# First full version of the language-model tower: embedding gather, LSTM recurrence, pattern feed-forward and three-stage top-k tail, in raw engine blocks with hand-placed semaphores

A Trainium2 kernel in raw Bass, reviewed for correctness before it was run.

## The reference

~~~python
import numpy as np
import jax
import jax.numpy as jnp
def _softmax(x, axis=-1):
    return jax.nn.softmax(x, axis=axis)
def _gelu(x):
    return jax.nn.gelu(x, approximate=True)
def _silu(x):
    return jax.nn.silu(x)
def _sigmoid(x):
    return jax.nn.sigmoid(x)
def _layernorm(x, axis=-1, eps=1e-05):
    m = jnp.mean(x, axis=axis, keepdims=True)
    v = jnp.var(x, axis=axis, keepdims=True)
    return (x - m) / jnp.sqrt(v + eps)
def _scatter_add(tgt, idx, src, axis=0):
    return tgt.at[idx].add(src)
def _segment_sum(src, seg, n):
    return jax.ops.segment_sum(src, seg, n)
kernel_name = 'mk_lm_tower_d1_tok_ids1024_r4_537f68'
def setup_inputs(seed: int=0):
    np.random.seed(seed)
    _w = jnp.asarray
    def _rec_inputs():
        import jax
        import jax.numpy as jnp
        _rk = jax.random.key(seed)
        x = jax.random.randint(jax.random.fold_in(_rk, 1), (32, 128), 0, 12564, jnp.int32)
        return x
    x = _rec_inputs()
    def _L0_tok_setup():
        import jax, jax.numpy as jnp
        import numpy as np
        NUM_EMBEDDINGS = 50257
        EMBEDDING_DIM = 256
        key = jax.random.key(seed)
        k_x, k_w = jax.random.split(key)
        x = jax.random.randint(k_x, (8, 512), 0, NUM_EMBEDDINGS, dtype=jnp.int32)
        w = jax.random.normal(k_w, (NUM_EMBEDDINGS, EMBEDDING_DIM), dtype=jnp.float32)
        return {'x': x, 'w': w}
    _L0_tok_all = _L0_tok_setup()
    _L0_tok_in = {k: v for k, v in _L0_tok_all.items() if k in ('w',)}
    del _L0_tok_all
    def _L0_attn_setup():
        import jax, jax.numpy as jnp
        import numpy as np
        import math
        INPUT_SIZE = 256
        HIDDEN = 256
        SEQ_LEN = 64
        BATCH = 128
        def _lstm(input_seq, w, u, bias):
            H = u.shape[0]
            B = input_seq.shape[1]
            x_proj = jnp.einsum('sbi,ih->sbh', input_seq, w) + bias
            def step(carry, xp_t):
                h_prev, c_prev = carry
                g = xp_t + h_prev @ u
                gates = jax.nn.sigmoid(g[:, :3 * H])
                c_cand = jnp.tanh(g[:, 3 * H:])
                ig, fg, og = (gates[:, :H], gates[:, H:2 * H], gates[:, 2 * H:])
                c = fg * c_prev + ig * c_cand
                h = og * jnp.tanh(c)
                return ((h, c), h)
            init = (jnp.zeros((B, H), dtype=input_seq.dtype), jnp.zeros((B, H), dtype=input_seq.dtype))
            _, hs = jax.lax.scan(step, init, x_proj)
            return hs
        key = jax.random.key(seed)
        k1, k2, k3, k4 = jax.random.split(key, 4)
        stddev = 1.0 / math.sqrt(HIDDEN)
        input_seq = jax.random.normal(k1, (SEQ_LEN, BATCH, INPUT_SIZE), dtype=jnp.float32)
        w = jax.random.uniform(k2, (INPUT_SIZE, 4 * HIDDEN), minval=-stddev, maxval=stddev, dtype=jnp.float32)
        u = jax.random.uniform(k3, (HIDDEN, 4 * HIDDEN), minval=-stddev, maxval=stddev, dtype=jnp.float32)
        bias = jax.random.uniform(k4, (4 * HIDDEN,), minval=-stddev, maxval=stddev, dtype=jnp.float32)
        return {'input_seq': input_seq, 'w': w, 'u': u, 'bias': bias}
    _L0_attn_all = _L0_attn_setup()
    _L0_attn_in = {k: v for k, v in _L0_attn_all.items() if k in ('w', 'u', 'bias')}
    del _L0_attn_all
    def _L0_ffn_setup():
        import jax, jax.numpy as jnp
        import numpy as np
        def gelu(x):
            return jax.nn.gelu(x, approximate=False)
        key = jax.random.key(seed)
        ks = jax.random.split(key, 6)
        B, S, d_model = (4, 512, 256)
        n_input, n_process, n_output, d_pv = (2048, 1024, 2048, 128)
        s = 0.02
        return {'x': jax.random.normal(ks[0], (B, S, d_model), jnp.float32), 'input_patterns': jax.random.normal(ks[1], (n_input, d_model), jnp.float32) * s, 'process_input_weights': jax.random.normal(ks[2], (n_process, n_input), jnp.float32) * s, 'process_values': jax.random.normal(ks[3], (n_process, d_pv), jnp.float32) * s, 'output_input_weights': jax.random.normal(ks[4], (n_output, d_pv), jnp.float32) * s, 'output_patterns': jax.random.normal(ks[5], (n_output, d_model), jnp.float32) * s}
    _L0_ffn_all = _L0_ffn_setup()
    _L0_ffn_in = {k: v for k, v in _L0_ffn_all.items() if k in ('input_patterns', 'process_input_weights', 'process_values', 'output_input_weights', 'output_patterns')}
    del _L0_ffn_all
    return {'x': x, 'L0_tok_w': _L0_tok_in['w'], 'L0_attn_w': _L0_attn_in['w'], 'L0_attn_u': _L0_attn_in['u'], 'L0_attn_bias': _L0_attn_in['bias'], 'L0_ffn_input_patterns': _L0_ffn_in['input_patterns'], 'L0_ffn_process_input_weights': _L0_ffn_in['process_input_weights'], 'L0_ffn_process_values': _L0_ffn_in['process_values'], 'L0_ffn_output_input_weights': _L0_ffn_in['output_input_weights'], 'L0_ffn_output_patterns': _L0_ffn_in['output_patterns']}
def reference(x, L0_tok_w, L0_attn_w, L0_attn_u, L0_attn_bias, L0_ffn_input_patterns, L0_ffn_process_input_weights, L0_ffn_process_values, L0_ffn_output_input_weights, L0_ffn_output_patterns):
    import jax
    import jax.numpy as jnp
    def _L0_tok_ref(x, w):
        import jax, jax.numpy as jnp
        import numpy as np
        NUM_EMBEDDINGS = 50257
        EMBEDDING_DIM = 256
        return jnp.take(w, x, axis=0)
    def _L0_attn_ref(input_seq, w, u, bias):
        import jax, jax.numpy as jnp
        import numpy as np
        import math
        INPUT_SIZE = 256
        HIDDEN = 256
        SEQ_LEN = 64
        BATCH = 128
        def _lstm(input_seq, w, u, bias):
            H = u.shape[0]
            B = input_seq.shape[1]
            x_proj = jnp.einsum('sbi,ih->sbh', input_seq, w) + bias
            def step(carry, xp_t):
                h_prev, c_prev = carry
                g = xp_t + h_prev @ u
                gates = jax.nn.sigmoid(g[:, :3 * H])
                c_cand = jnp.tanh(g[:, 3 * H:])
                ig, fg, og = (gates[:, :H], gates[:, H:2 * H], gates[:, 2 * H:])
                c = fg * c_prev + ig * c_cand
                h = og * jnp.tanh(c)
                return ((h, c), h)
            init = (jnp.zeros((B, H), dtype=input_seq.dtype), jnp.zeros((B, H), dtype=input_seq.dtype))
            _, hs = jax.lax.scan(step, init, x_proj)
            return hs
        return _lstm(input_seq, w, u, bias)
    def _L0_ffn_ref(x, input_patterns, process_input_weights, process_values, output_input_weights, output_patterns):
        import jax, jax.numpy as jnp
        import numpy as np
        def gelu(x):
            return jax.nn.gelu(x, approximate=False)
        B, S, d_model = x.shape
        n_input = input_patterns.shape[0]
        n_process = process_input_weights.shape[0]
        n_output = output_input_weights.shape[0]
        k_input = max(n_input // 8, 64)
        k_process = max(n_process // 8, 32)
        k_output = max(n_output // 8, 64)
        input_acts = gelu(jnp.einsum('bsd,nd->bsn', x, input_patterns))
        input_acts_seq = input_acts.mean(axis=1)
        top_input_acts, top_input_idx = jax.lax.top_k(input_acts_seq, k_input)
        brow = jnp.arange(B)[:, None]
        input_repr = jnp.zeros((B, n_input), x.dtype).at[brow, top_input_idx].set(top_input_acts)
        process_acts = gelu(jnp.einsum('bn,pn->bp', input_repr, process_input_weights))
        top_process_acts, top_process_idx = jax.lax.top_k(process_acts, k_process)
        selected_process_values = process_values[top_process_idx]
        process_weights = jax.nn.softmax(top_process_acts, axis=-1)
        aggregated_value = jnp.einsum('bk,bkd->bd', process_weights, selected_process_values)
        output_acts_seq = gelu(jnp.einsum('bd,od->bo', aggregated_value, output_input_weights))
        top_output_acts, top_output_idx = jax.lax.top_k(output_acts_seq, k_output)
        selected_output_patterns = output_patterns[top_output_idx]
        out_per_seq = jnp.einsum('bk,bkm->bm', top_output_acts, selected_output_patterns)
        output = jnp.broadcast_to(out_per_seq[:, None, :], (B, S, d_model))
        return output
    h = _L0_tok_ref(x, L0_tok_w)
    h = h + _L0_attn_ref(_layernorm(h, axis=-1), L0_attn_w, L0_attn_u, L0_attn_bias)
    h = h + _L0_ffn_ref(_layernorm(h, axis=-1), L0_ffn_input_patterns, L0_ffn_process_input_weights, L0_ffn_process_values, L0_ffn_output_input_weights, L0_ffn_output_patterns)
    return h
_drawn_inputs = setup_inputs
def setup_inputs(seed=0):
    import zlib
    import numpy as np
    out = dict(_drawn_inputs(seed))
    spreads = {}
    factors = {'L0_attn_bias': 3.935,
     'L0_ffn_input_patterns': 8.0,
     'L0_ffn_process_input_weights': 8.0,
     'L0_ffn_process_values': 8.0,
     'L0_ffn_output_input_weights': 8.0,
     'L0_ffn_output_patterns': 8.0}
    for name, (base, spread) in spreads.items():
        noise = np.random.default_rng([zlib.crc32(name.encode()), seed]).standard_normal(out[name].shape)
        drawn = base * np.exp(spread * noise) if base else spread * noise
        out[name] = jnp.asarray(drawn.astype(out[name].dtype))
    for name, factor in factors.items():
        out[name] = (out[name] * factor).astype(out[name].dtype)
    return out
~~~

## The kernel

A first version; none has passed the check yet.

The kernel runs the whole tower in one launch. It gathers token rows, normalises them and runs the 32-step LSTM with matmuls split into high and low float32r parts. The pattern activations of the previous pair of rows are computed in the gaps of the recurrence. The reciprocal square root of each layer norm is moved to the Pool engine as a power, so that ScalarE keeps to tanh and gelu. A tail then finds each top-k threshold by a two-bit radix search, applies the masked products and adds one result row per sequence to the residual.

~~~python
from contextlib import ExitStack
import concourse.bass as bass
from concourse import mybir
F32 = mybir.dt.float32
F32R = mybir.dt.float32r
F16 = mybir.dt.float16
I32 = mybir.dt.int32
U32 = mybir.dt.uint32
ALU = mybir.AluOpType
ACT = mybir.ActivationFunctionType
AX_X = mybir.AxisListType.X
P = 128
EPS = 1e-5
def lm_tower(nc, x, tok_w, attn_w, attn_u, attn_bias, in_pat, proc_in_w, proc_val, out_in_w, out_pat, out):
    T, B = x.shape
    D = tok_w.shape[1]
    G4 = attn_w.shape[1]
    H = G4 // 4
    NI, NP = in_pat.shape[0], proc_in_w.shape[0]
    DV = proc_val.shape[1]
    NO = out_in_w.shape[0]
    K_IN, K_PROC, K_OUT = max(NI // 8, 64), max(NP // 8, 32), max(NO // 8, 64)
    KC = D // P
    NCH = NI // P
    PAIRS = T // 2
    Q = P // T
    NQ, PQ, OQ = NI // Q, NP // Q, NO // Q
    PT = NP // P
    GRP = NCH // 2
    STEP_GRP = GRP // 2
    FB = 4
    DIGITS = 16
    EARLY = 6
    assert B == P and H == D and KC == 2 and Q == 4 and NCH == PAIRS == 16 and PT == 8
    ctx = ExitStack()
    with ctx:
        def sb(name, shape, dt=F32, stack=ctx):
            return stack.enter_context(nc.sbuf_tensor(name, shape, dt))
        def sem(name):
            return ctx.enter_context(nc.semaphore(name))
        hx = sb("hx", [P, T, D])
        proc_wT = sb("proc_wT", [P, NCH, NP])
        sums = sb("sums", [P, 4, Q, T])
        ident = sb("ident", [P, P])
        same_row = sb("same_row", [P, P])
        same_row16 = sb("same_row16", [P, P], F16)
        same_rowr = sb("same_rowr", [P, T], F32R)
        before = sb("before", [P, P])
        before16 = sb("before16", [P, P], F16)
        digit_bits = sb("digit_bits", [P, DIGITS + 1, 4], U32)
        digit_unit = sb("digit_unit", [P, DIGITS])
        minus_half = sb("minus_half", [P, 2])
        idx_rows = sb("idx_rows", [T, P], I32)
        idx_f = sb("idx_f", [T, P])
        idx = sb("idx", [P, T], U32)
        with ExitStack() as early:
            w_hi = sb("w_hi", [P, KC, G4], F32R, early)
            w_lo = sb("w_lo", [P, KC, G4], F32R, early)
            u_hi = sb("u_hi", [P, KC, G4], F32R, early)
            u_lo = sb("u_lo", [P, KC, G4], F32R, early)
            bias_hl = sb("bias_hl", [P, G4], F32R, early)
            ones_r = sb("ones_r", [P, P], F32R, early)
            patT_hi = sb("patT_hi", [P, KC, NI], F32R, early)
            patT_lo = sb("patT_lo", [P, KC, NI], F32R, early)
            piw_nat = sb("piw_nat", [P, PT, P], F32, early)
            gelu_out = sb("gelu_out", [P, 2, 4, P], F32, early)
            t_if = sb("t_if", [P, 2 * H], F32, early)
            t_o = sb("t_o", [P, H], F32, early)
            t_g = sb("t_g", [P, H], F32, early)
            keep = sb("keep", [P, H], F32, early)
            gain = sb("gain", [P, H], F32, early)
            cell2 = sb("cell2", [P, H], F32, early)
            t_c = sb("t_c", [P, H], F32, early)
            h2 = sb("h2", [P, H], F32, early)
            xn = sb("xn", [P, D], F32, early)
            yn = sb("yn", [P, 2, D], F32, early)
            hT_hi = sb("hT_hi", [P, KC, P], F32R, early)
            hT_lo = sb("hT_lo", [P, KC, P], F32R, early)
            xT_hi = sb("xT_hi", [P, KC, P], F32R, early)
            xT_lo = sb("xT_lo", [P, KC, P], F32R, early)
            yT_hi = sb("yT_hi", [P, KC, 2, P], F32R, early)
            yT_lo = sb("yT_lo", [P, KC, 2, P], F32R, early)
            stats = sb("stats", [P, 2, 6], F32, early)
            mean_var = sb("mean_var", [P, 2, 2], F32, early)
            var_eps = sb("var_eps", [P, 2], F32, early)
            rstd = sb("rstd", [P, 2], F32, early)
        w_nat = proc_wT[:, 12:14, :]
        u_nat = proc_wT[:, 14:16, :]
        pat_nat = proc_wT[:, 8:12, :].rearrange("p a (b d) -> p (a b) d", d=D)
        bias_nat = proc_wT[:, 7, :]
        with ExitStack() as late:
            opat = sb("opat", [P, NO // P, D], F32, late)
            pval = sb("pval", [P, PT, DV + 1], F32, late)
            out_w_nat = sb("out_w_nat", [P, NO // P, DV], F32, late)
            out_wT = sb("out_wT", [P, NO], F32, late)
            vals = sb("vals", [P, NQ], F32, late)
            wv = sb("wv", [P, NQ], F32, late)
            hit = sb("hit", [P, NQ], F32, late)
            gt = sb("gt", [P, NQ], F32, late)
            eq = sb("eq", [P, NQ], F32, late)
            cum = sb("cum", [P, NQ], F32, late)
            masked = sb("masked", [P, NQ], F32, late)
            expd = sb("expd", [P, PQ], F32, late)
            selT = sb("selT", [P, NQ], F32, late)
            cnt = sb("cnt", [P, 4], F16, late)
            cand = sb("cand", [P, 4], U32, late)
            base = sb("base", [P, 1], U32, late)
            inc = sb("inc", [P, 1], U32, late)
            digit = sb("digit", [P, 1], F32, late)
            dhit = sb("dhit", [P, 3], F32, late)
            sign = sb("sign", [P, 4], F32, late)
            lim = sb("lim", [P, 1], F32, late)
            rmax = sb("rmax", [P, 1], F32, late)
            rmax_row = sb("rmax_row", [1, P], F32, late)
            rmax_all = sb("rmax_all", [1, P], F32, late)
            nmax = sb("nmax", [P, 1], F32, late)
            part = sb("part", [P, DV + 1], F32, late)
            rden = sb("rden", [P, T], F32, late)
            aggT = sb("aggT", [P, T], F32, late)
            res_hi = sb("res_hi", [P, D], F32R, late)
            res_lo = sb("res_lo", [P, D], F32R, late)
        bank = [ctx.enter_context(nc.psum_tensor(f"bank{n}", [P, 512], F32)) for n in range(8)]
        gates = bank[0:2]
        hT_ps = bank[2][:, 0:256].rearrange("p (k b) -> p k b", k=KC)
        xT_ps = bank[2][:, 256:512].rearrange("p (k b) -> p k b", k=KC)
        yT_ps = bank[3][:, :].rearrange("p (k s b) -> p k s b", k=KC, s=2)
        qT_ps = bank[3]
        ffn_ps = bank[4:8]
        idx_in, w_in, u_in, bias_in, pat_in, piw_in, tail_in = map(
            sem, ["idx_in", "w_in", "u_in", "bias_in", "pat_in", "piw_in", "tail_in"])
        gathered = [sem(f"gathered{t}") for t in range(EARLY)]
        gathered_rest = sem("gathered_rest")
        zeroed_c = sem("zeroed_c")
        zeroed, consts, idx_cast, idx_T, idx_done = map(sem, ["zeroed", "consts", "idx_cast", "idx_T", "idx_done"])
        bias_zero, w_split, u_split, bias_split, b_hi = map(
            sem, ["bias_zero", "w_split", "u_split", "bias_split", "b_hi"])
        w_his, u_his = map(sem, ["w_his", "u_his"])
        patT_done, patT_his, patT_los = map(sem, ["patT_done", "patT_his", "patT_los"])
        gates_if, gates_og = map(sem, ["gates_if", "gates_og"])
        tanh_if, tanh_g, tanh_o, tanh_c = map(sem, ["tanh_if", "tanh_g", "tanh_o", "tanh_c"])
        kept, gained, celled, h_done, h_added = map(sem, ["kept", "gained", "celled", "h_done", "h_added"])
        stat_done, aggr_done, eps_done, rstd_done = map(sem, ["stat_done", "aggr_done", "eps_done", "rstd_done"])
        xn_done, yn_done = map(sem, ["xn_done", "yn_done"])
        hT_done, hT_his, hT_los = map(sem, ["hT_done", "hT_his", "hT_los"])
        xT_done, xT_his, xT_los = map(sem, ["xT_done", "xT_his", "xT_los"])
        yT_done, yT_his, yT_los = map(sem, ["yT_done", "yT_his", "yT_los"])
        qT_done, qT_kept = map(sem, ["qT_done", "qT_kept"])
        ffn_done, gelu_done, summed = map(sem, ["ffn_done", "gelu_done", "summed"])
        vals_T, vals_in = map(sem, ["vals_T", "vals_in"])
        pe_tail, act_tail, dve_tail = map(sem, ["pe_tail", "act_tail", "dve_tail"])
        counted, totaled, stepped = map(sem, ["counted", "totaled", "stepped"])
        digited, inced, canded = map(sem, ["digited", "inced", "canded"])
        row_ps, row_added, stored = map(sem, ["row_ps", "row_added", "stored"])
        block = ctx.enter_context(nc.Block())
        def flat(ap):
            return ap.rearrange("p a b -> p (a b)")
        @block.sync
        def _(sp):
            sp.dma_start(idx_rows[:], x).then_inc(idx_in, 16)
            sp.dma_start(w_nat, attn_w.rearrange("(k p) n -> p k n", p=P)).then_inc(w_in, 16)
            sp.wait_ge(bias_zero, 1)
            sp.dma_start(bias_nat[0:1, :], attn_bias.rearrange("(a n) -> a n", a=1)).then_inc(bias_in, 16)
            sp.dma_start(bias_nat[32:33, :], attn_bias.rearrange("(a n) -> a n", a=1)).then_inc(bias_in, 16)
            sp.dma_start(u_nat, attn_u.rearrange("(k p) n -> p k n", p=P)).then_inc(u_in, 16)
            sp.dma_start(pat_nat, in_pat.rearrange("(c p) d -> p c d", p=P)).then_inc(pat_in, 16)
            def load_piw(i):
                sp.dma_start(piw_nat[:], proc_in_w[:, bass.ds(i * P, P)].rearrange("(a p) n -> p a n", p=P)
                             ).then_inc(piw_in, 16)
            load_piw(0)
            sp.wait_ge(qT_done, 2)
            load_piw(1)
            with sp.Fori(2, PAIRS) as i:
                sp.wait_ge(qT_done, i * 2)
                load_piw(i)
            sp.wait_ge(ffn_done, GRP * PAIRS)
            sp.dma_start(pval[:, :, 0:DV], proc_val.rearrange("(c p) d -> p c d", p=P)).then_inc(tail_in, 16)
            sp.dma_start(out_w_nat[:], out_in_w.rearrange("(c p) d -> p c d", p=P)).then_inc(tail_in, 16)
            sp.dma_start(opat[:], out_pat.rearrange("(c p) d -> p c d", p=P)).then_inc(tail_in, 16)
            for n in range(T // 4):
                sp.wait_ge(row_added, 2 * (n + 1))
                sp.dma_start(out[4 * n:4 * n + 4].rearrange("t b d -> b t d"), hx[:, 4 * n:4 * n + 4, :]
                             ).then_inc(stored, 16)
            sp.wait_ge(stored, 16 * (T // 4))
        @block.gpsimd
        def _(pool):
            pool.memset(ident[:], 0.0).then_inc(zeroed, 1)
            pool.memset(bias_nat, 0.0).then_inc(bias_zero, 1)
            pool.memset(minus_half[:], -0.5).then_inc(consts, 1)
            pool.wait_ge(zeroed, 1)
            pool.affine_select(out=ident[:], in_=ident[:], compare_op=ALU.not_equal, fill=1.0, base=0,
                               pattern=[[-1, P]], channel_multiplier=1).then_inc(consts, 1)
            pool.wait_ge(idx_done, 1)
            for t in range(T):
                pool.indirect_dma_start(hx[:, t, :], None, tok_w, bass.IndirectOffsetOnAxis(ap=idx[:, t:t + 1], axis=0)
                                        ).then_inc(gathered[t] if t < EARLY else gathered_rest, 16)
                if t == 1:
                    pass
            def pow_rstd(n):
                pool.wait_ge(eps_done, n + 1)
                pool.tensor_tensor(rstd[:], var_eps[:], minus_half[:], ALU.pow).then_inc(rstd_done, 1)
            pow_rstd(0)
            pow_rstd(1)
            pow_rstd(2)
            with pool.Fori(3, T + 1) as n:
                pow_rstd(n)
            pool.memset(same_row[:], 0.0).then_inc(zeroed, 1)
            pool.memset(before[:], 0.0).then_inc(zeroed, 1)
            pool.memset(digit_bits[:], 0).then_inc(zeroed, 1)
            n = 4
            for d in range(-(Q - 1), Q):
                pool.wait_ge(zeroed, n)
                pool.affine_select(out=same_row[:], in_=same_row[:], compare_op=ALU.not_equal, fill=1.0,
                                   base=T * d, pattern=[[-1, P]], channel_multiplier=1).then_inc(zeroed, 1)
                n += 1
            for d in range(1, Q):
                pool.wait_ge(zeroed, n)
                pool.affine_select(out=before[:], in_=before[:], compare_op=ALU.not_equal, fill=1.0,
                                   base=T * d, pattern=[[-1, P]], channel_multiplier=1).then_inc(zeroed, 1)
                n += 1
            for k in range(DIGITS):
                unit = 1 << (30 - 2 * k)
                for j in range(1, 4):
                    bits = unit * j if k else (unit if j == 1 else 0x7F800000)
                    pool.memset(digit_bits[:, k, j:j + 1], bits).then_inc(consts, 1)
                pool.memset(digit_unit[:, k:k + 1], float(unit)).then_inc(consts, 1)
            pool.wait_ge(zeroed, n)
            pool.wait_ge(consts, 2 + 4 * DIGITS)
            pool.wait_ge(ffn_done, GRP * PAIRS)
            pool.memset(pval[:, :, DV:DV + 1], 1.0).then_inc(consts, 1)
        CONSTS = 3 + 4 * DIGITS
        @block.tensor
        def _(pe):
            def tr(o, i):
                return pe.transpose(o, i, ident[:])
            def x_transposes(t):
                pe.wait_ge(xn_done, t + 1)
                if not (isinstance(t, int) and t == 0):
                    pe.wait_ge(xT_los, t)
                for k in range(KC):
                    last = tr(xT_ps[:, k, :], xn[:, k * P:(k + 1) * P])
                last.then_inc(xT_done, 1)
            def x_products(t, alone=False):
                pe.wait_ge(xT_his, t + 1)
                pe.wait_ge(xT_los, t + 1)
                if not alone:
                    pe.wait_ge(tanh_o, t)
                for half in range(2):
                    cols = slice(half * 512, half * 512 + 512)
                    pe.matmul(gates[half][:], ones_r[:], bias_hl[:, cols], start=True, stop=False)
                    for n, (a, b) in enumerate(((xT_hi, w_hi), (xT_hi, w_lo), (xT_lo, w_hi))):
                        for k in range(KC):
                            last = pe.matmul(gates[half][:], a[:, k, :], b[:, k, cols], start=False,
                                             stop=alone and n == 2 and k == KC - 1)
                    if alone:
                        last.then_inc((gates_if, gates_og)[half], 1)
            def h_transposes(t):
                pe.wait_ge(h_done, t + 1)
                for k in range(KC):
                    last = tr(hT_ps[:, k, :], h2[:, k * P:(k + 1) * P])
                last.then_inc(hT_done, 1)
            def h_products(t):
                pe.wait_ge(hT_his, t)
                for half in range(2):
                    cols = slice(half * 512, half * 512 + 512)
                    for n, (a, b) in enumerate(((hT_hi, u_hi), (hT_hi, u_lo), (hT_lo, u_hi))):
                        if half == 0 and n == 2:
                            pe.wait_ge(hT_los, t)
                        for k in range(KC):
                            last = pe.matmul(gates[half][:], a[:, k, :], b[:, k, cols], start=False,
                                             stop=n == 2 and k == KC - 1)
                    last.then_inc((gates_if, gates_og)[half], 1)
            def y_transposes(i):
                pe.wait_ge(yn_done, i * 2)
                pe.wait_ge(qT_kept, i * 2)
                for s in range(2):
                    for k in range(KC):
                        last = tr(yT_ps[:, k, s, :], yn[:, s, k * P:(k + 1) * P])
                last.then_inc(yT_done, 1)
            def q_transposes(i, s):
                if s == 0:
                    pe.wait_ge(piw_in, 16 * (i + 1))
                    if not (isinstance(i, int) and i == 0):
                        pe.wait_ge(yT_los, i)
                else:
                    pe.wait_ge(qT_kept, i * 2 + 1)
                for a in range(4):
                    last = tr(qT_ps[:, a * P:(a + 1) * P], piw_nat[:, 4 * s + a, :])
                last.then_inc(qT_done, 1)
            def ffn_group(i, g, free):
                n = (i - 1) * GRP + g
                if free:
                    pe.wait_ge(gelu_done, n - FB + 1)
                for c in range(2):
                    ch = slice((2 * g + c) * P, (2 * g + c + 1) * P)
                    for m, (a, b) in enumerate(((patT_hi, yT_hi), (patT_lo, yT_hi), (patT_hi, yT_lo))):
                        if g == 0 and c == 0 and m == 2:
                            pe.wait_ge(yT_los, i)
                        for k in range(KC):
                            last = pe.matmul(ffn_ps[g % FB][:, c * 256:c * 256 + 256], a[:, k, ch],
                                             b[:, k].rearrange("p s b -> p (s b)"),
                                             start=m == 0 and k == 0, stop=m == 2 and k == KC - 1)
                last.then_inc(ffn_done, 1)
            def pattern_transposes(g):
                if g >= FB:
                    pe.wait_ge(patT_los, g - FB + 1)
                for c in range(2):
                    for k in range(KC):
                        last = tr(ffn_ps[g % FB][:, (c * 2 + k) * P:(c * 2 + k + 1) * P],
                                  pat_nat[:, 2 * g + c, k * P:(k + 1) * P])
                last.then_inc(patT_done, 1)
            def step(i, s, mode):
                t = i * 2 + s
                first = mode == "first"
                if s == 0 and not first:
                    y_transposes(i)
                if not (first and s == 0):
                    h_transposes(t - 1)
                    h_products(t)
                if not (mode == "last" and s == 1):
                    x_transposes(t + 1)
                q_transposes(i, s)
                for g in range(STEP_GRP):
                    g += s * STEP_GRP
                    if first:
                        if g == 0:
                            pe.wait_ge(pat_in, 16)
                        pattern_transposes(g)
                    else:
                        if g == 0:
                            pe.wait_ge(yT_his, i)
                            if mode == "second":
                                pe.wait_ge(patT_los, GRP)
                        ffn_group(i, g, free=not (mode == "second" and g < FB))
                if not (mode == "last" and s == 1):
                    x_products(t + 1)
            pe.wait_ge(consts, 2)
            pe.wait_ge(idx_cast, 1)
            pe.transpose(bank[3][:, 0:T], idx_f[:], ident[0:T, 0:T]).then_inc(idx_T, 1)
            x_transposes(0)
            pe.wait_ge(w_split, 1)
            pe.wait_ge(bias_split, 1)
            x_products(0, alone=True)
            step(0, 0, "first")
            pe.wait_ge(u_split, 1)
            step(0, 1, "first")
            for s in range(2):
                step(1, s, "second")
            with pe.Fori(2, PAIRS - 1) as i:
                for s in range(2):
                    step(i, s, "loop")
            for s in range(2):
                step(PAIRS - 1, s, "last")
            y_transposes(PAIRS)
            pe.wait_ge(yT_his, PAIRS)
            for g in range(GRP):
                ffn_group(PAIRS, g, free=True)
            pe_n = [0]
            def told(ins):
                pe_n[0] += 1
                ins.then_inc(pe_tail, 1)
            def values_back(src, chunks):
                for g in range(chunks):
                    last = tr(bank[5][:, g * P:(g + 1) * P], src[:, g * P:(g + 1) * P])
                told(last)
            def search(n):
                pe.wait_ge(counted, (DIGITS + 2) * n + 1)
                pe.matmul(bank[6][:, 0:1], same_row16[:], cnt[:, 0:1], start=True, stop=True).then_inc(totaled, 1)
                with pe.Fori(0, DIGITS) as k:
                    pe.wait_ge(counted, k + ((DIGITS + 2) * n + 2))
                    pe.matmul(bank[6][:, 0:3], same_row16[:], cnt[:, 0:3], start=True, stop=True).then_inc(totaled, 1)
                pe.wait_ge(counted, (DIGITS + 2) * (n + 1))
                pe.matmul(bank[6][:, 0:1], same_row16[:], cnt[:, 0:1], start=True, stop=False)
                pe.matmul(bank[6][:, 0:1], before16[:], cnt[:, 1:2], start=False, stop=True).then_inc(totaled, 1)
            pe.wait_ge(summed, GRP * PAIRS)
            for g in range(4):
                last = tr(bank[4][:, g * P:(g + 1) * P], sums[:, g].rearrange("p c t -> p (c t)"))
            told(last)
            pe.wait_ge(tail_in, 48)
            for b in range(4):
                for a in range(4):
                    last = tr(bank[b][:, a * P:(a + 1) * P], out_w_nat[:, 4 * b + a, :])
            told(last)
            search(0)
            pe.wait_ge(dve_tail, 2)
            values_back(masked, 4)
            pe.wait_ge(dve_tail, 3)
            for n in range(NCH):
                c, g = n // 4, n % 4
                for j in range(Q):
                    last = pe.matmul(bank[7][T * j:T * (j + 1), 0:PQ], selT[:, g * P + c * T:g * P + (c + 1) * T],
                                     proc_wT[:, n, j * PQ:(j + 1) * PQ], start=n == 0, stop=n == NCH - 1,
                                     tile_position=(0, T * j))
            told(last)
            pe.wait_ge(dve_tail, 4)
            pe.transpose(bank[4][0:1, 0:P], rmax[:], ident[:])
            told(pe.transpose(bank[4][0:1, 0:P], rmax[:], ident[:]))
            pe.wait_ge(dve_tail, 5)
            told(pe.matmul(bank[4][:, 256:257], rmax_all[0:1, :], ident[0:1, 0:1], start=True, stop=True))
            search(1)
            pe.wait_ge(dve_tail, 7)
            values_back(masked, 2)
            pe.wait_ge(dve_tail, 8)
            for h in range(2):
                for c in range(Q):
                    last = pe.matmul(bank[7][T * c:T * (c + 1), 0:DV + 1], selT[:, h * P + c * T:h * P + (c + 1) * T],
                                     pval[:, 2 * c + h, :], start=h == 0, stop=h == 1, tile_position=(0, T * c))
            told(last)
            pe.wait_ge(dve_tail, 9)
            pe.matmul(bank[4][:, 0:T], part[:, 0:DV], same_row[:, 0:T], start=True, stop=True)
            told(pe.matmul(bank[4][:, 64:64 + T], part[:, DV:DV + 1].to_broadcast([P, P]), same_row[:, 0:T],
                           start=True, stop=True))
            pe.wait_ge(dve_tail, 10)
            for j in range(Q):
                last = pe.matmul(bank[7][T * j:T * (j + 1), :], aggT[:], out_wT[:, j * OQ:(j + 1) * OQ],
                                 start=True, stop=True, tile_position=(0, T * j))
            told(last)
            search(2)
            pe.wait_ge(dve_tail, 11)
            values_back(masked, 4)
            pe.wait_ge(dve_tail, 12)
            for g in range(4):
                for c in range(Q):
                    last = pe.matmul(bank[7][T * c:T * (c + 1), 0:D], selT[:, g * P + c * T:g * P + (c + 1) * T],
                                     opat[:, 4 * c + g, :], start=g == 0, stop=g == 3, tile_position=(0, T * c))
            told(last)
            pe.wait_ge(dve_tail, 13)
            for n in range(T // 2):
                if n >= 4:
                    pe.wait_ge(row_added, n - 3)
                for r in range(2):
                    row = same_rowr[:, 2 * n + r:2 * n + r + 1].to_broadcast([P, P])
                    pe.matmul(bank[n % 4][:, r * D:(r + 1) * D], row, res_hi[:], start=True, stop=False)
                    last = pe.matmul(bank[n % 4][:, r * D:(r + 1) * D], row, res_lo[:], start=False, stop=True)
                last.then_inc(row_ps, 1)
        @block.scalar
        def _(act):
            def copy(o, i):
                return act.activation(o, i, ACT.Copy)
            def gate_tanhs(t):
                act.wait_ge(gates_if, t + 1)
                act.activation(t_if[:], gates[0][:], ACT.Tanh, scale=0.5).then_inc(tanh_if, 1)
                act.wait_ge(gates_og, t + 1)
                act.activation(t_g[:], gates[1][:, H:2 * H], ACT.Tanh).then_inc(tanh_g, 1)
                act.activation(t_o[:], gates[1][:, 0:H], ACT.Tanh, scale=0.5).then_inc(tanh_o, 1)
            def x_hi(t):
                act.wait_ge(xT_done, t + 1)
                copy(flat(xT_hi[:]), flat(xT_ps)).then_inc(xT_his, 1)
            def gelu(i, g, free):
                n = (i - 1) * GRP + g
                act.wait_ge(ffn_done, n + 1)
                if free:
                    act.wait_ge(summed, n - 1)
                act.activation(gelu_out[:, g % 2].rearrange("p a b -> p (a b)"), ffn_ps[g % FB][:],
                               ACT.Gelu).then_inc(gelu_done, 1)
            def y_hi(i):
                act.wait_ge(yT_done, i)
                copy(yT_hi[:].rearrange("p k s b -> p (k s b)"), yT_ps.rearrange("p k s b -> p (k s b)")
                     ).then_inc(yT_his, 1)
            def step(i, s, mode):
                t = i * 2 + s
                first = mode == "first"
                if not (first and s == 0):
                    act.wait_ge(hT_done, t)
                    copy(flat(hT_hi[:]), flat(hT_ps)).then_inc(hT_his, 1)
                if s == 0 and not first:
                    y_hi(i)
                gate_tanhs(t)
                if not (mode == "last" and s == 1):
                    x_hi(t + 1)
                act.wait_ge(celled, t + 1)
                act.activation(t_c[:], cell2[:], ACT.Tanh, scale=0.5).then_inc(tanh_c, 1)
                act.wait_ge(qT_done, t + 1)
                copy(proc_wT[:, bass.ds(i, 1), 512 * s:512 * s + 512].rearrange("p a n -> p (a n)"), qT_ps[:]
                     ).then_inc(qT_kept, 1)
                for g in range(STEP_GRP):
                    g += s * STEP_GRP
                    if first:
                        act.wait_ge(patT_done, g + 1)
                        copy(patT_hi[:, :, 2 * g * P:(2 * g + 2) * P].rearrange("p k (c n) -> p c k n", c=2),
                             ffn_ps[g % FB][:].rearrange("p (c k n) -> p c k n", c=2, k=KC)).then_inc(patT_his, 1)
                    else:
                        gelu(i, g, free=not (mode == "second" and g < 2))
            x_hi(0)
            act.wait_ge(w_in, 16)
            copy(flat(w_hi[:]), flat(w_nat)).then_inc(w_his, 1)
            act.wait_ge(u_in, 16)
            act.activation(flat(u_hi[:]), flat(u_nat), ACT.Copy, scale=0.5).then_inc(u_his, 1)
            for s in range(2):
                step(0, s, "first")
            for s in range(2):
                step(1, s, "second")
            with act.Fori(2, PAIRS - 1) as i:
                for s in range(2):
                    step(i, s, "loop")
            for s in range(2):
                step(PAIRS - 1, s, "last")
            y_hi(PAIRS)
            for g in range(GRP):
                gelu(PAIRS, g, free=True)
            act.wait_ge(pe_tail, 2)
            for b in range(4):
                last = copy(out_wT[:, b * 512:(b + 1) * 512], bank[b][:])
            last.then_inc(act_tail, 1)
            act.wait_ge(pe_tail, 4)
            act.wait_ge(dve_tail, 2)
            act.activation(vals[:, 0:PQ], bank[7][:, 0:PQ], ACT.Gelu).then_inc(act_tail, 1)
            act.wait_ge(dve_tail, 6)
            act.activation(expd[:], vals[:, 0:PQ], ACT.Exp, bias=nmax[:]).then_inc(act_tail, 1)
            act.wait_ge(pe_tail, 10)
            act.wait_ge(dve_tail, 7)
            act.activation(vals[:], bank[7][:], ACT.Gelu).then_inc(act_tail, 1)
        @block.vector
        def _(dve):
            dve.wait_ge(idx_in, 16)
            dve.tensor_copy(idx_f[:], idx_rows[:]).then_inc(idx_cast, 1)
            dve.wait_ge(idx_T, 1)
            dve.tensor_copy(idx[:], bank[3][:, 0:T]).then_inc(idx_done, 1)
            dve.memset(cell2[:], 0.0).then_inc(zeroed_c, 1)
            dve.memset(keep[:], 1.0).then_inc(zeroed_c, 1)
            def norm(n, h_of=None, x_of=None):
                parts = [(0, h_of)] if h_of is not None else []
                parts += [(1, x_of)] if x_of is not None else []
                for j, t in parts:
                    last = dve.bn_stats(stats[:, j, :], hx[:, bass.ds(t, 1), :].rearrange("p a d -> p (a d)"))
                last.then_inc(stat_done, 1)
                dve.wait_ge(stat_done, n + 1)
                dve.wait_ge(idx_in, 16)
                for j, t in parts:
                    last = dve.bn_aggr(mean_var[:, j, :], stats[:, j, :])
                last.then_inc(aggr_done, 1)
                dve.wait_ge(aggr_done, n + 1)
                a, b = parts[0][0], parts[-1][0] + 1
                dve.tensor_scalar(var_eps[:, a:b], mean_var[:, a:b, 1], EPS, None, ALU.add).then_inc(eps_done, 1)
            def norm_end(n, h_of=None, x_of=None, s=0):
                dve.wait_ge(rstd_done, n + 1)
                if h_of is not None:
                    dve.tensor_scalar(yn[:, s, :], hx[:, bass.ds(h_of, 1), :].rearrange("p a d -> p (a d)"),
                                      mean_var[:, 0, 0:1], rstd[:, 0:1], ALU.subtract, ALU.mult).then_inc(yn_done, 1)
                if x_of is not None:
                    if not (isinstance(x_of, int) and x_of == 0):
                        dve.wait_ge(xT_done, x_of)
                    dve.tensor_scalar(xn[:], hx[:, bass.ds(x_of, 1), :].rearrange("p a d -> p (a d)"),
                                      mean_var[:, 1, 0:1], rstd[:, 1:2], ALU.subtract, ALU.mult).then_inc(xn_done, 1)
            def x_lo(t):
                dve.wait_ge(xT_his, t + 1)
                dve.tensor_tensor(flat(xT_lo[:]), flat(xT_ps), flat(xT_hi[:]).bitcast(F32), ALU.subtract
                                  ).then_inc(xT_los, 1)
            def sum_gelu(i, g):
                dve.wait_ge(gelu_done, (i - 1) * GRP + g + 1)
                c, g0 = (2 * g) // 4, (2 * g) % 4
                dve.tensor_reduce(sums[:, g0:g0 + 2, c, bass.ds((i - 1) * 2, 2)],
                                  gelu_out[:, g % 2].rearrange("p (c s) b -> p c s b", c=2), AX_X, ALU.add
                                  ).then_inc(summed, 1)
            def y_lo(i):
                dve.wait_ge(yT_his, i)
                dve.tensor_tensor(yT_lo[:].rearrange("p k s b -> p (k s b)"), yT_ps.rearrange("p k s b -> p (k s b)"),
                                  yT_hi[:].rearrange("p k s b -> p (k s b)").bitcast(F32), ALU.subtract
                                  ).then_inc(yT_los, 1)
            def step(i, s, mode):
                t = i * 2 + s
                first = mode == "first"
                last_step = mode == "last" and s == 1
                ahead = mode != "last"
                if not (first and s == 0):
                    dve.wait_ge(hT_his, t)
                    dve.tensor_tensor(flat(hT_lo[:]), flat(hT_ps), flat(hT_hi[:]).bitcast(F32), ALU.subtract
                                      ).then_inc(hT_los, 1)
                if s == 0 and not first:
                    y_lo(i)
                dve.wait_ge(tanh_if, t + 1)
                dve.scalar_tensor_tensor(out=keep[:], in0=t_if[:, H:2 * H], scalar=1.0, in1=cell2[:],
                                         op0=ALU.add, op1=ALU.mult).then_inc(kept, 1)
                if not last_step:
                    x_lo(t + 1)
                dve.wait_ge(tanh_g, t + 1)
                dve.scalar_tensor_tensor(out=gain[:], in0=t_if[:, 0:H], scalar=1.0, in1=t_g[:],
                                         op0=ALU.add, op1=ALU.mult).then_inc(gained, 1)
                dve.wait_ge(kept, t + 1)
                dve.wait_ge(gained, t + 1)
                dve.scalar_tensor_tensor(out=cell2[:], in0=keep[:], scalar=0.5, in1=gain[:],
                                         op0=ALU.mult, op1=ALU.add).then_inc(celled, 1)
                dve.wait_ge(tanh_o, t + 1)
                dve.wait_ge(tanh_c, t + 1)
                dve.scalar_tensor_tensor(out=h2[:], in0=t_o[:], scalar=1.0, in1=t_c[:],
                                         op0=ALU.add, op1=ALU.mult).then_inc(h_done, 1)
                dve.wait_ge(h_done, t + 1)
                row = hx[:, bass.ds(t, 1), :].rearrange("p a d -> p (a d)")
                dve.scalar_tensor_tensor(out=row, in0=h2[:], scalar=0.5, in1=row,
                                         op0=ALU.mult, op1=ALU.add).then_inc(h_added, 1)
                if ahead and isinstance(t, int):
                    if t + 2 < EARLY:
                        dve.wait_ge(gathered[t + 2], 16)
                dve.wait_ge(h_added, t + 1)
                norm(t + 2, t, t + 2 if ahead else None)
                if not first:
                    sum_gelu(i, s * STEP_GRP)
                norm_end(t + 2, t, t + 2 if ahead else None, s)
                if first:
                    for g in range(STEP_GRP):
                        g += s * STEP_GRP
                        dve.wait_ge(patT_his, g + 1)
                        cols = slice(2 * g * P, (2 * g + 2) * P)
                        dve.tensor_tensor(patT_lo[:, :, cols].rearrange("p k (c n) -> p c k n", c=2),
                                          ffn_ps[g % FB][:].rearrange("p (c k n) -> p c k n", c=2, k=KC),
                                          patT_hi[:, :, cols].bitcast(F32).rearrange("p k (c n) -> p c k n", c=2),
                                          ALU.subtract).then_inc(patT_los, 1)
                else:
                    for g in range(1, STEP_GRP):
                        sum_gelu(i, g + s * STEP_GRP)
            dve.wait_ge(gathered[0], 16)
            norm(0, x_of=0)
            norm_end(0, x_of=0)
            x_lo(0)
            dve.wait_ge(w_his, 1)
            dve.tensor_tensor(flat(w_lo[:]), flat(w_nat), flat(w_hi[:]).bitcast(F32), ALU.subtract
                              ).then_inc(w_split, 1)
            dve.wait_ge(consts, 2)
            dve.tensor_scalar(ones_r[:], ident[:], 0.0, 1.0, ALU.mult, ALU.add).then_inc(b_hi, 1)
            dve.wait_ge(bias_in, 32)
            dve.tensor_copy(bias_hl[:], bias_nat).then_inc(b_hi, 1)
            dve.wait_ge(b_hi, 2)
            dve.tensor_tensor(bias_hl[32:64, :], bias_nat[32:64, :], bias_hl[32:64, :].bitcast(F32), ALU.subtract
                              ).then_inc(bias_split, 1)
            dve.wait_ge(gathered[1], 16)
            norm(1, x_of=1)
            norm_end(1, x_of=1)
            dve.wait_ge(u_his, 1)
            dve.scalar_tensor_tensor(out=flat(u_lo[:]), in0=flat(u_nat), scalar=0.5, in1=flat(u_hi[:]).bitcast(F32),
                                     op0=ALU.mult, op1=ALU.subtract).then_inc(u_split, 1)
            dve.wait_ge(zeroed_c, 2)
            for s in range(2):
                step(0, s, "first")
            for s in range(2):
                step(1, s, "second")
            dve.wait_ge(gathered_rest, 16 * (T - EARLY))
            with dve.Fori(2, PAIRS - 1) as i:
                for s in range(2):
                    step(i, s, "loop")
            for s in range(2):
                step(PAIRS - 1, s, "last")
            y_lo(PAIRS)
            for g in range(GRP):
                sum_gelu(PAIRS, g)
            own = [0]
            def own_step(ins):
                own[0] += 1
                ins.then_inc(stepped, 1)
                dve.wait_ge(stepped, own[0])
            def select_top(n, v, total, k, weigh):
                rev = total - k + 1
                N = v.shape[1]
                first_count = (DIGITS + 2) * n
                dve.tensor_scalar(hit[:, 0:N], v, 0.0, None, ALU.is_ge, ALU.add, accum_out=cnt[:, 0:1]
                                  ).then_inc(counted, 1)
                dve.wait_ge(totaled, first_count + 1)
                own_step(dve.tensor_scalar(sign[:, 0:1], bank[6][:, 0:1], float(k), None, ALU.is_ge))
                dve.tensor_scalar(sign[:, 2:3], sign[:, 0:1], float(k - rev), float(rev), ALU.mult, ALU.add)
                own_step(dve.tensor_scalar(sign[:, 1:2], sign[:, 0:1], 2.0, -1.0, ALU.mult, ALU.add))
                dve.memset(base[:], 0)
                dve.tensor_copy(cand[:], digit_bits[:, 0, :])
                own_step(dve.tensor_scalar(wv[:, 0:N], v, sign[:, 1:2], None, ALU.mult))
                with dve.Fori(0, DIGITS) as it:
                    for j in range(3):
                        last = dve.tensor_scalar(hit[:, 0:N], wv[:, 0:N], cand[:, j + 1:j + 2].bitcast(F32), None,
                                                 ALU.is_ge, ALU.add, accum_out=cnt[:, j:j + 1])
                    last.then_inc(counted, 1)
                    dve.wait_ge(totaled, it + (first_count + 2))
                    dve.tensor_scalar(dhit[:], bank[6][:, 0:3], sign[:, 2:3], None, ALU.is_ge, ALU.add,
                                      accum_out=digit[:]).then_inc(digited, 1)
                    dve.wait_ge(digited, it + (DIGITS * n + 1))
                    dve.tensor_scalar(inc[:], digit[:], digit_unit[:, bass.ds(it, 1)], None, ALU.mult
                                      ).then_inc(inced, 1)
                    dve.wait_ge(inced, it + (DIGITS * n + 1))
                    dve.tensor_tensor(base[:], base[:], inc[:], ALU.bitwise_or).then_inc(canded, 1)
                    dve.wait_ge(canded, it * 2 + (2 * DIGITS * n + 1))
                    dve.tensor_tensor(cand[:], digit_bits[:, bass.ds(it + 1, 1), :].rearrange("p a b -> p (a b)"),
                                      base[:].to_broadcast([P, 4]), ALU.bitwise_or).then_inc(canded, 1)
                    dve.wait_ge(canded, it * 2 + (2 * DIGITS * n + 2))
                own_step(dve.tensor_scalar(sign[:, 3:4], base[:].bitcast(F32), sign[:, 1:2], None, ALU.mult))
                thr = sign[:, 3:4]
                dve.tensor_scalar(gt[:, 0:N], v, thr, None, ALU.is_gt, ALU.add, accum_out=cnt[:, 0:1])
                own_step(dve.tensor_scalar(eq[:, 0:N], v, thr, None, ALU.is_equal, ALU.add, accum_out=cnt[:, 1:2]))
                dve.sem_inc(counted, 1)
                dve.tensor_tensor_scan(cum[:, 0:N], eq[:, 0:N], eq[:, 0:N], 0.0, ALU.add, ALU.bypass)
                dve.wait_ge(totaled, first_count + DIGITS + 2)
                own_step(dve.tensor_scalar(lim[:], bank[6][:, 0:1], -1.0, float(k), ALU.mult, ALU.add))
                own_step(dve.scalar_tensor_tensor(out=hit[:, 0:N], in0=cum[:, 0:N], scalar=lim[:], in1=eq[:, 0:N],
                                                  op0=ALU.is_le, op1=ALU.mult))
                own_step(dve.tensor_tensor(gt[:, 0:N], gt[:, 0:N], hit[:, 0:N], ALU.add))
                dve.tensor_tensor(masked[:, 0:N], gt[:, 0:N], weigh, ALU.mult).then_inc(dve_tail, 1)
            dve.wait_ge(consts, CONSTS)
            dve.wait_ge(zeroed, 4 + (2 * Q - 1) + (Q - 1))
            dve.tensor_copy(same_row16[:], same_row[:])
            dve.tensor_copy(before16[:], before[:])
            dve.tensor_copy(same_rowr[:], same_row[:, 0:T])
            dve.wait_ge(pe_tail, 1)
            own_step(dve.tensor_scalar(vals[:], bank[4][:], 1.0 / B, None, ALU.mult))
            dve.sem_inc(dve_tail, 1)
            select_top(0, vals[:], NI, K_IN, vals[:])
            dve.wait_ge(pe_tail, 3)
            dve.tensor_copy(selT[:], bank[5][:]).then_inc(dve_tail, 1)
            dve.wait_ge(act_tail, 2)
            v2 = vals[:, 0:PQ]
            dve.tensor_reduce(rmax[:], v2, AX_X, ALU.max).then_inc(dve_tail, 1)
            dve.wait_ge(pe_tail, 5)
            own_step(dve.tensor_copy(rmax_row[:], bank[4][0:1, 0:P]))
            own_step(dve.tensor_reduce(rmax_all[0:1, 0:T], rmax_row[0:1, :].rearrange("p (c t) -> p t c", c=Q),
                                       AX_X, ALU.max))
            for c in range(1, Q):
                last = dve.tensor_copy(rmax_all[0:1, c * T:(c + 1) * T], rmax_all[0:1, 0:T])
            last.then_inc(dve_tail, 1)
            dve.wait_ge(pe_tail, 6)
            dve.tensor_scalar(nmax[:], bank[4][:, 256:257], -1.0, None, ALU.mult).then_inc(dve_tail, 1)
            dve.wait_ge(act_tail, 3)
            select_top(1, v2, NP, K_PROC, expd[:])
            dve.wait_ge(pe_tail, 7)
            dve.tensor_copy(selT[:, 0:2 * P], bank[5][:, 0:2 * P]).then_inc(dve_tail, 1)
            dve.wait_ge(pe_tail, 8)
            dve.tensor_copy(part[:], bank[7][:, 0:DV + 1]).then_inc(dve_tail, 1)
            dve.wait_ge(pe_tail, 9)
            own_step(dve.reciprocal(rden[:], bank[4][:, 64:64 + T]))
            dve.wait_ge(act_tail, 1)
            dve.tensor_tensor(aggT[:], bank[4][:, 0:T], rden[:], ALU.mult).then_inc(dve_tail, 1)
            dve.wait_ge(act_tail, 4)
            select_top(2, vals[:], NO, K_OUT, vals[:])
            dve.wait_ge(pe_tail, 11)
            dve.tensor_copy(selT[:], bank[5][:]).then_inc(dve_tail, 1)
            dve.wait_ge(pe_tail, 12)
            own_step(dve.tensor_copy(res_hi[:], bank[7][:, 0:D]))
            dve.tensor_tensor(res_lo[:], bank[7][:, 0:D], res_hi[:].bitcast(F32), ALU.subtract
                              ).then_inc(dve_tail, 1)
            for n in range(T // 2):
                dve.wait_ge(row_ps, n + 1)
                rows = hx[:, 2 * n:2 * n + 2, :].rearrange("p t d -> p (t d)")
                dve.tensor_tensor(rows, rows, bank[n % 4][:], ALU.add).then_inc(row_added, 1)
_INS = ["x", "L0_tok_w", "L0_attn_w", "L0_attn_u", "L0_attn_bias", "L0_ffn_input_patterns",
        "L0_ffn_process_input_weights", "L0_ffn_process_values", "L0_ffn_output_input_weights",
        "L0_ffn_output_patterns"]
_OUT = ((32, 128, 256), "float32")
def kernel(**inputs):
    import numpy as _np
    import concourse.bacc as _bacc
    from concourse import mybir as _mybir
    from concourse.bass_utils import run_bass_kernel_spmd as _run
    nc = _bacc.Bacc("TRN2", target_bir_lowering=False, num_devices=1)
    arrays, args = {}, []
    for name in _INS:
        a = _np.ascontiguousarray(inputs[name])
        arrays[f"in_{name}_dram"] = a
        args.append(nc.dram_tensor(f"in_{name}_dram", a.shape, _mybir.dt.from_np(a.dtype), kind="ExternalInput").ap())
    shape, dtype = _OUT
    args.append(nc.dram_tensor("out_dram", shape, _mybir.dt.from_np(_np.dtype(dtype)), kind="ExternalOutput").ap())
    lm_tower(nc, *args)
    r = _run(nc, [arrays], core_ids=[0])
    return r.results[0]["out_dram"]
~~~

## The check

The check is the build for the chip, then a run in the instruction-level simulator with its race detector on. The run must end, and the outputs must be finite and agree with the reference within bounds. The ways it can end:

A. it passes
B. a data race: two accesses to the same memory (SBUF, PSUM or DRAM) that nothing orders, a PSUM bank conflict among them
C. a semaphore race: a wait that different increments can meet, or an increment or clear that is not ordered with a wait and can change what the wait sees
D. deadlock or hang: instructions wait on each other for ever, whether the build finds the cycle, the simulator stops, or the run times out
E. NaN or inf turns up in an output or on the way
F. wrong values: finite, but they differ from the reference by more than the check allows
G. a read of memory that was never written or still holds another tile's data, or an access out of bounds
H. the build refuses the kernel: no space, an operand or instruction that the hardware rules do not allow, or a check of the builder such as low-precision accumulation
I. the chip stops the program with an error

## The review, before the run

**Counts across engines, norm pipeline (highest risk).** DVE calls `norm(0, x_of=0)`, `norm(1, x_of=1)`, then in every step `norm(t + 2, t, t + 2 if ahead else None)`. With T = 32, t runs 0..31, so n runs 0..33: 34 norms and 34 increments of `eps_done`. Each `norm_end` does `dve.wait_ge(rstd_done, n + 1)`, and the last one, at t = 31, needs 34.

Pool is the only incrementer of `rstd_done`. It runs `pow_rstd(0)`, `(1)`, `(2)`, then `pool.Fori(3, T + 1)`, which gives n = 3..32. That makes 33 increments.

The loop end is exclusive. `sp.Fori(2, PAIRS)` loads chunks 2..15 of 16, and `Fori(2, PAIRS - 1)` is followed by an explicit step 15.

The wait for 34 is therefore never met. `yn_done` stays at 31, and `y_transposes(PAIRS)` waits for 32. `ffn_done` stops at 120, while SP and Pool wait for `GRP * PAIRS` = 128. ACT waits for `summed` ≥ 118 in `gelu(PAIRS - 1, 7)`. Every engine is blocked.

**Uninitialised column.** For n = 0 and 1 only `var_eps[:, 1:2]` is written, yet Pool reads `var_eps[:]`. Nothing has set column 0; the memset beside `cell2` goes to `keep`. The simulator gives NaN there, so `rstd[:, 0]` is NaN. That column is first used at n = 2, after both columns have been rewritten. The output is unaffected, but a check on intermediate values would stop here, before the hang.

**PSUM.**
- Bank 2 holds `hT_ps` and `xT_ps`. `h_transposes` waits for `h_done`, which DVE raises after `x_lo`. `x_transposes` follows `h_products`, which waits for `hT_los`. Safe.
- Bank 3 alternates between yT and qT under `qT_kept` and `yT_los`. Safe.
- Gates: `x_products(t + 1)` waits for `tanh_o` ≥ t + 1. Safe.
- Banks 4–7: the `gelu_done` wait at n − 3 covers four banks. The first reuse is covered by `patT_los` ≥ 8. Safe.
- A second `start=True` group in one bank begins only after the first group is complete. The Trainium skill's PSUM page says only bits are cleared, not data. The tail's interleaved groups sit in separate 32-partition quadrants.

**SBUF reuse.**
- The late buffers reach roughly 57 KiB into the early region and overlay only w, u, bias, ones and patT. Their writers wait for `ffn_done` 128 or `pe_tail`, after PE's last read.
- The views of `proc_wT` (chunks 7, 8–15) are consumed before ACT overwrites those chunks.
- `piw_nat` is single-buffered behind `qT_done`. `gelu_out` has two slots behind `summed` ≥ n − 1.
- `xn`, `yn`, `h2`, `cell2`, `t_c` and the split operands each have an ordering chain.
- The total is about 199 KiB per partition, which fits.

**Other counts.** `consts` reaches 67 and `zeroed` 14, both as waited. `counted` and `totaled` advance 18 per search. The `pe_tail`, `dve_tail` and `act_tail` waits match their increments. `bias_in` 32, `tail_in` 48 and `gathered_rest` 416 are waits on complete sums.

**Numerics and layout.** The doubled state (`cell2`, `h2`, u scaled by 0.5) agrees with the sigmoid identity. Gate order is i, f, o, candidate. The chunk order 4c + g agrees between `sums`, `selT` and `proc_wT`. Ties are resolved by the scan plus `before16`. fp16 counts up to 512 are exact.

**Builder.** `accum_out` into the F16 `cnt`, and `ALU.pow` on Pool, are the forms it might refuse.

**Least trust:** the trip count of Pool's reciprocal-root loop against DVE's 34 norms. Next comes column 0 of `var_eps`.

Chances: A 2%, B 4%, C 2%, D 68%, E 9%, F 2%, G 7%, H 5%, I 1%.

Forecast: D

## The result

The version read memory that it had not written, or went out of bounds.

~~~text
RuntimeError: Attempt to read data for sbuf tensor var_eps (id: 49) accessed memory that's partially uninitialized
~~~

## The repair

A later version passed the same check. Against the failing version:

~~~diff
--- before.py
+++ after.py
@@ -130,7 +130,7 @@
             sem, ["idx_in", "w_in", "u_in", "bias_in", "pat_in", "piw_in", "tail_in"])
         gathered = [sem(f"gathered{t}") for t in range(EARLY)]
         gathered_rest = sem("gathered_rest")
-        zeroed_c = sem("zeroed_c")
+        zeroed_c, stats_seen = sem("zeroed_c"), sem("stats_seen")
         zeroed, consts, idx_cast, idx_T, idx_done = map(sem, ["zeroed", "consts", "idx_cast", "idx_T", "idx_done"])
         bias_zero, w_split, u_split, bias_split, b_hi = map(
             sem, ["bias_zero", "w_split", "u_split", "bias_split", "b_hi"])
@@ -201,7 +201,7 @@
             pow_rstd(0)
             pow_rstd(1)
             pow_rstd(2)
-            with pool.Fori(3, T + 1) as n:
+            with pool.Fori(3, T + 2) as n:
                 pow_rstd(n)
             pool.memset(same_row[:], 0.0).then_inc(zeroed, 1)
             pool.memset(before[:], 0.0).then_inc(zeroed, 1)
@@ -220,7 +220,7 @@
             for k in range(DIGITS):
                 unit = 1 << (30 - 2 * k)
                 for j in range(1, 4):
-                    bits = unit * j if k else (unit if j == 1 else 0x7F800000)
+                    bits = unit * j if k else (unit if j == 1 else 0x7F7FFFFF)
                     pool.memset(digit_bits[:, k, j:j + 1], bits).then_inc(consts, 1)
                 pool.memset(digit_unit[:, k:k + 1], float(unit)).then_inc(consts, 1)
             pool.wait_ge(zeroed, n)
@@ -516,7 +516,8 @@
             dve.wait_ge(idx_T, 1)
             dve.tensor_copy(idx[:], bank[3][:, 0:T]).then_inc(idx_done, 1)
             dve.memset(cell2[:], 0.0).then_inc(zeroed_c, 1)
-            dve.memset(keep[:], 1.0).then_inc(zeroed_c, 1)
+            dve.memset(var_eps[:], 1.0).then_inc(zeroed_c, 1)
+            dve.wait_ge(zeroed_c, 2)
             def norm(n, h_of=None, x_of=None):
                 parts = [(0, h_of)] if h_of is not None else []
                 parts += [(1, x_of)] if x_of is not None else []
@@ -524,7 +525,7 @@
                     last = dve.bn_stats(stats[:, j, :], hx[:, bass.ds(t, 1), :].rearrange("p a d -> p (a d)"))
                 last.then_inc(stat_done, 1)
                 dve.wait_ge(stat_done, n + 1)
-                dve.wait_ge(idx_in, 16)
+                dve.sem_inc(stats_seen, 1)
                 for j, t in parts:
                     last = dve.bn_aggr(mean_var[:, j, :], stats[:, j, :])
                 last.then_inc(aggr_done, 1)
@@ -590,6 +591,7 @@
                 if ahead and isinstance(t, int):
                     if t + 2 < EARLY:
                         dve.wait_ge(gathered[t + 2], 16)
+                dve.wait_ge(idx_in, 16)
                 dve.wait_ge(h_added, t + 1)
                 norm(t + 2, t, t + 2 if ahead else None)
                 if not first:
@@ -627,7 +629,6 @@
             dve.wait_ge(u_his, 1)
             dve.scalar_tensor_tensor(out=flat(u_lo[:]), in0=flat(u_nat), scalar=0.5, in1=flat(u_hi[:]).bitcast(F32),
                                      op0=ALU.mult, op1=ALU.subtract).then_inc(u_split, 1)
-            dve.wait_ge(zeroed_c, 2)
             for s in range(2):
                 step(0, s, "first")
             for s in range(2):
@@ -661,7 +662,7 @@
                 own_step(dve.tensor_scalar(wv[:, 0:N], v, sign[:, 1:2], None, ALU.mult))
                 with dve.Fori(0, DIGITS) as it:
                     for j in range(3):
-                        last = dve.tensor_scalar(hit[:, 0:N], wv[:, 0:N], cand[:, j + 1:j + 2].bitcast(F32), None,
+                        last = dve.tensor_scalar((hit, gt, eq)[j][:, 0:N], wv[:, 0:N], cand[:, j + 1:j + 2].bitcast(F32), None,
                                                  ALU.is_ge, ALU.add, accum_out=cnt[:, j:j + 1])
                     last.then_inc(counted, 1)
                     dve.wait_ge(totaled, it + (first_count + 2))
~~~

## Which parts matter

Each of these was run through the same check:

- the repair without its part at lines 527 to 527 (from `dve.wait_ge(idx_in, 16)`) of the failing version: passed the check
- the repair without its part at lines 593 to 593 (from `dve.wait_ge(h_added, t + 1)`) of the failing version: passed the check
- only the part of the repair at lines 223 to 519 (from `bits = unit * j if k else (unit if j == 1 else 0x7F800000)`) of the failing version: deadlocked ("DeadlockException: Deadlock detected! / simulate(): machine quiescent with 20 timeline(s) still parked — deadlock: /   core 0 I-1076: parked on SemWait { wait: SyncWait { sync_type: semaphore, id: 146, ant_name: Some("yn_done"), wait_mode: sem_ge_imm, wait_value: Some(32), wait_reg: None }, receive_overhead_ns: 12 }")
- the repair without its part at lines 204 to 204 (from `with pool.Fori(3, T + 1) as n:`) of the failing version: deadlocked ("DeadlockException: Deadlock detected! / simulate(): machine quiescent with 20 timeline(s) still parked — deadlock: /   core 0 I-1076: parked on SemWait { wait: SyncWait { sync_type: semaphore, id: 147, ant_name: Some("yn_done"), wait_mode: sem_ge_imm, wait_value: Some(32), wait_reg: None }, receive_overhead_ns: 12 }")
- the repair without its part at lines 630 to 664 (from `dve.wait_ge(zeroed_c, 2)`) of the failing version: failed with a data race ("RaceCondition: Single-core race (core 0) / WRITE(hit) without proper synchronization with prior op WRITE(hit) which is DVE instruction #622, but this WRITE is only synchronized with DVE instructions through #621. / Prior Instruction I-2235 : DVE TensorScalarPtr out=[dt.float32@hit_set:[[512, 128], [1, 512]], dt.float16@cnt_set:[[4, 128], [1, 1]]] in=[dt.float32@wv_set:[[512, 128], [1, 512]], dt.float32@cand_set+1:[[4, 128], [1, 1]]] op0=AluOpType.is_ge reverse0=False op1=AluOpType.add reverse1=False apply_transpose=False is_tensor_scalar_addr=False is_sc")
- only the part of the repair at lines 133 to 133 (from `zeroed_c = sem("zeroed_c")`) of the failing version: read memory that it had not written, or went out of bounds, as before

## Why

**The fault.** `var_eps` is a [128, 2] tile. Column 0 serves the norm of the finished row h, and column 1 serves the norm of the next input row x. The first call is `norm(0, x_of=0)`, which has no h row, so `parts` is `[(1, 0)]`. Then `a, b = parts[0][0], parts[-1][0] + 1` gives a = 1 and b = 2, and `dve.tensor_scalar(var_eps[:, a:b], ...)` writes column 1 only.

That instruction raises `eps_done` to 1. Pool passes `pool.wait_ge(eps_done, n + 1)` with n = 0 and runs `pool.tensor_tensor(rstd[:], var_eps[:], minus_half[:], ALU.pow)` over both columns. Nothing has written column 0: in the failing version the second memset beside `cell2` goes to `keep`. Half of what Pool reads of `var_eps` is unwritten, hence "partially uninitialized". The semaphore orders the read correctly, but the producer covers one column and the consumer reads two.

**What removes it.** `dve.memset(var_eps[:], 1.0)` writes both columns before any norm. The added `dve.wait_ge(zeroed_c, 2)` orders that memset before the first column write, and so before `eps_done`. With only the part at lines 223 to 519, which holds the memset and the wait, the run gets past the read and deadlocks later. That part also holds the change of 0x7F800000 to 0x7F7FFFFF, but this constant goes into `digit_bits` and does not touch `var_eps`.

The memset makes the operand defined; it corrects no result. For n = 0 and 1 `norm_end` uses only `rstd[:, 1:2]`. At n = 2 both columns are rewritten before column 0 is used. Dropping the memset of `keep` is harmless, because every step writes `keep` before reading it.

**Two more faults lay behind it.**

- Pool's loop bound. DVE runs norms n = 0 to 33. Pool ran n = 0, 1, 2 and then 3 to 32, so `rstd_done` stopped at 33. On DVE, the last step's `norm_end` waits for 34 ahead of its `yn_done` increment, so `yn_done` stays at 31. On PE, `y_transposes(PAIRS)` comes after all the steps and waits for 32. That is the printed wait: `yn_done`, value 32. `pool.Fori(3, T + 2)` adds the missing trip; the repair without it deadlocks on the same wait.
- The search loop. Its three `tensor_scalar` instructions all wrote `hit` with no wait between them. The repair without lines 630 to 664 fails with a race of WRITE(hit) against WRITE(hit). Giving each a buffer, `(hit, gt, eq)[j]`, removes the conflict. The other change in that part deletes a `zeroed_c` wait that the earlier wait had made redundant.

**Not needed, or not settled.** The repair passes without the part at line 527 (`stats_seen` in place of the `idx_in` wait), and also without the part at line 593 (the added `idx_in` wait). Leaving out both together was not run. The part at line 133 only declares a semaphore; alone it fails as before.

No run isolates the 0x7F7FFFFF constant, so whether infinity as a candidate would have failed the check is open. The memset without its wait was not run. Nor was the smallest set the runs suggest: memset with wait, loop bound, and separate buffers.

## On a chip

The unwritten read should do no harm to the output on a chip: by the code, column 0 of `rstd` is not used until both columns have been rewritten, so here only the checker objects. The short Pool loop behind it would hang a chip too, since the code leaves a wait for 34 with 33 increments and the Trainium skill's page on debugging hangs names unsatisfiable semaphore waits as a cause.

## The review in hindsight

The review found the cause but chose D. It wrote that "only `var_eps[:, 1:2]` is written, yet Pool reads `var_eps[:]`" and that "Nothing has set column 0", which is exactly the printed error. It had also noted that "The output is unaffected", and it ranked the place second.

That is true but does not decide what fails first. The review itself noted that a check "would stop here, before the hang". `pow_rstd(0)` is Pool's first norm instruction, while the missing `rstd_done` increment is only felt at the last of 34 norms. Letter G needs only the read, not a use of its result. The review treated the read as a NaN passing through an unused column and gave G 7%.

The deadlock it worked out was real: two runs show it, with the `yn_done` wait for 32 that it named.

It missed the third fault. Its SBUF section does not list `hit`, although `for j in range(3)` writes `hit[:, 0:N]` three times with no wait between.

## What to carry to other kernels

When one engine fills a slice of a small tile and another reads the whole tile, compare the two extents on the first trips, where optional parts are absent; a semaphore does not make unwritten columns defined. For an operand like that of Pool's `tensor_tensor` here, the checker refuses such a read even if its result is never used, so a value being unused is no reason to clear it. When several faults are found, rank them by when they execute. Give scratch outputs of back-to-back Vector instructions separate buffers or a wait, since the race detector objected here to two unordered writes of `hit`.
